# A change to a kernel

A Trainium2 kernel in Tile for eight cores. Each change is traced through the code before it is run; then its result is given, and at the end why.

## The inputs

From the reference program:

~~~python
kernel_name = 'mk_adj_preln_d1_adj_512_30dd0a'
_drawn_inputs = setup_float32
def setup_float32(seed: int = 0):
    np.random.seed(seed)
    _w = jnp.asarray
    def _rec_inputs():
        import jax
        import jax.numpy as jnp
        _gk = jax.random.key(0)
        x = -0.0002928 + 1 * jax.random.normal(jax.random.fold_in(_gk, 1), (16, 1024, 512), jnp.float32)
        _a = jax.random.bernoulli(jax.random.fold_in(_gk, 2), 0.03125, (1024, 1024))
        _af = _a.astype(jnp.float32)
        adj = _af
        return x, adj
    x, adj = _rec_inputs()
    def _L0_gnn_setup():
        import jax, jax.numpy as jnp
        import numpy as np
        B, N, D, H = (4, 2048, 512, 8)
        HD = D // H
        key = jax.random.key(0)
        ks = jax.random.split(key, 10)
        x = jax.random.normal(ks[0], (B, N, D), dtype=jnp.float32)
        adj = (jax.random.uniform(ks[1], (N, N)) < 0.1).astype(jnp.float32)
        s = 1.0 / np.sqrt(D)
        Wq = jax.random.normal(ks[2], (D, D), dtype=jnp.float32) * s
        Wk = jax.random.normal(ks[3], (D, D), dtype=jnp.float32) * s
        Wv = jax.random.normal(ks[4], (D, D), dtype=jnp.float32) * s
        Wo = jax.random.normal(ks[5], (D, D), dtype=jnp.float32) * s
        bq = jnp.zeros((D,), jnp.float32)
        bk = jnp.zeros((D,), jnp.float32)
        bv = jnp.zeros((D,), jnp.float32)
        bo = jnp.zeros((D,), jnp.float32)
        return {'x': x, 'adj': adj, 'Wq': Wq, 'bq': bq, 'Wk': Wk, 'bk': bk, 'Wv': Wv, 'bv': bv, 'Wo': Wo, 'bo': bo}
    _L0_gnn_all = _L0_gnn_setup()
    _L0_gnn_in = {k: v for k, v in _L0_gnn_all.items() if k in ('Wq', 'bq', 'Wk', 'bk', 'Wv', 'bv', 'Wo', 'bo', )}
    del _L0_gnn_all
    return {
        "x": x,
        "adj": adj,
        "L0_gnn_Wq": _L0_gnn_in["Wq"],
        "L0_gnn_bq": _L0_gnn_in["bq"],
        "L0_gnn_Wk": _L0_gnn_in["Wk"],
        "L0_gnn_bk": _L0_gnn_in["bk"],
        "L0_gnn_Wv": _L0_gnn_in["Wv"],
        "L0_gnn_bv": _L0_gnn_in["bv"],
        "L0_gnn_Wo": _L0_gnn_in["Wo"],
        "L0_gnn_bo": _L0_gnn_in["bo"],
    }
def setup_float32(seed=0):
    import zlib
    import numpy as np
    out = dict(_drawn_inputs(seed))
    spreads = {'L0_gnn_bq': (0.0, 0.8),
     'L0_gnn_bk': (0.0, 0.8),
     'L0_gnn_bv': (0.0, 0.1),
     'L0_gnn_bo': (0.0, 0.1)}
    factors = {}
    for name, (base, spread) in spreads.items():
        noise = np.random.default_rng([zlib.crc32(name.encode()), seed]).standard_normal(out[name].shape)
        drawn = base * np.exp(spread * noise) if base else spread * noise
        out[name] = jnp.asarray(drawn.astype(out[name].dtype))
    for name, factor in factors.items():
        out[name] = (out[name] * factor).astype(out[name].dtype)
    return out
def setup_inputs():
    return {k: jnp.asarray(v).astype(jnp.bfloat16) for k, v in setup_float32(0).items()}
~~~

## The kernel

This version passes the check below.

~~~python
from contextlib import ExitStack
from concourse import bass, mybir
from concourse.libnrt import PhysicalAddress, get_dma_mask_from_physical, logical_to_physical_core_id
from concourse.masks import make_identity
AF = mybir.ActivationFunctionType
ALU = mybir.AluOpType
F32 = mybir.dt.float32
BF = mybir.dt.bfloat16
ET = mybir.EngineType
P = 128
H = 8
D = 512
N = 1024
GROUP = [list(range(8))]
def input_shard_spec():
    return {}
SAFE = 8 * 70.0
TINY = 1e-36
class Filler:
    def __init__(self, name, cost, release, deadline, fn, after=()):
        self.name, self.cost, self.release, self.deadline, self.fn, self.after = name, cost, release, deadline, fn, after
        self.slot = None
        self.lead = 2 if name[0] == "t" else 1
def place(fill, ng, load):
    left = list(fill)
    credit = 0
    def ready(f):
        return not any(f in o.after for o in left)
    for g in range(ng - 1, -1, -1):
        credit = min(credit, load) + load
        while True:
            forced = [f for f in left if f.release >= g and f.deadline >= g and ready(f)]
            cand = [f for f in left if f.deadline >= g and ready(f)]
            if forced:
                c = max(forced, key=lambda f: (f.deadline >= 10 ** 5, f.deadline, fill.index(f)))
            elif cand and credit > 0:
                c = max(cand, key=lambda f: (f.release, fill.index(f)))
            else:
                break
            c.slot = g if c.release <= g else c.release
            left.remove(c)
            credit -= c.cost if c.slot == g else 0
            for p in c.after:
                p.deadline = min(p.deadline, c.slot - (c.slot < ng) * p.lead)
    for f in left:
        f.slot = -1
def exact_softmax_path(tc, ins, out, bad):
    nc = tc.nc
    x, adj = ins["x"], ins["adj"]
    with tc.If(bad != 0):
        with tc.sbuf_pool(name="fc", bufs=1) as fc, tc.sbuf_pool(name="fw", bufs=2) as fw, \
                tc.psum_pool(name="fs", bufs=2) as fs, tc.psum_pool(name="fm", bufs=2) as fm:
            idn = fc.tile([P, P], BF, name="f_idn")
            make_identity(nc, idn[:])
            mhalf = fc.tile([P, 1], F32, name="f_mhalf")
            nc.gpsimd.memset(mhalf[:], -0.5)
            W = {}
            bias = {}
            for n in "qkvo":
                W[n] = fc.tile([P, 4, D], BF, name=f"f_W{n}")
                nc.sync.dma_start(out=W[n][:], in_=ins[f"L0_gnn_W{n}"][:, :].rearrange("(c p) d -> p c d", p=P))
                bias[n] = fc.tile([P, D], BF, name=f"f_b{n}")
                nc.sync.dma_start(out=bias[n][:], in_=ins[f"L0_gnn_b{n}"][:].partition_broadcast(P))
            neg = fc.tile([P, 8, N], F32, name="f_neg")
            for i in range(8):
                ab = fw.tile([P, N], BF, name="f_ab", tag="f_p")
                nc.sync.dma_start(out=ab[:], in_=adj[i * P:(i + 1) * P, :])
                nc.vector.tensor_scalar(neg[:, i, :], ab[:], -1.0, 1.0, ALU.mult, ALU.add)
                nc.vector.tensor_scalar(neg[:, i, :], neg[:, i, :], -1e9, None, ALU.mult)
            xt = fc.tile([P, 8, D], BF, name="f_xt")
            hT = fc.tile([P, 4, N], BF, name="f_hT")
            qT = fc.tile([P, 4, N], BF, name="f_qT")
            kT = fc.tile([P, 4, N], BF, name="f_kT")
            V = fc.tile([P, 8, D], BF, name="f_V")
            def flip(dst, src, n):
                w = fm.tile([P, 1024], BF, name="f_w", tag="f_w")
                for c in range(n):
                    nc.tensor.transpose(w[:, c * P:(c + 1) * P], src[:, c * P:(c + 1) * P], idn[:])
                nc.scalar.copy(dst, w[:, 0:n * P].rearrange("p (c k) -> p c k", c=n))
            def linear(n, i):
                w = fm.tile([P, D], F32, name="f_w", tag="f_w")
                for c in range(4):
                    nc.tensor.matmul(w[:], hT[:, c, i * P:(i + 1) * P], W[n][:, c, :], start=(c == 0), stop=(c == 3))
                return w
            with tc.For_i(0, 16, 1) as bi:
                nc.sync.dma_start(out=xt[:], in_=x[bass.ds(bi, 1), :, :].rearrange("o (t p) d -> p (o t) d", p=P))
                for i in range(8):
                    st = fw.tile([P, 6], F32, name="f_st")
                    mv = fw.tile([P, 2], F32, name="f_mv")
                    hn = fw.tile([P, D], BF, name="f_hn")
                    nc.vector.bn_stats(st[:], xt[:, i, :])
                    nc.vector.bn_aggr(mv[:], st[:])
                    nc.vector.tensor_scalar(mv[:, 1:2], mv[:, 1:2], 1e-5, None, ALU.add)
                    nc.gpsimd.tensor_tensor(mv[:, 1:2], mv[:, 1:2], mhalf[:], ALU.pow)
                    nc.vector.tensor_scalar(hn[:], xt[:, i, :], mv[:, 0:1], mv[:, 1:2], ALU.subtract, ALU.mult)
                    nc.vector.tensor_scalar(hn[:], hn[:], 0.0, None, ALU.max)
                    flip(hT[:, :, i * P:(i + 1) * P], hn, 4)
                for i in range(8):
                    for n, dst in (("q", qT), ("k", kT)):
                        r = fw.tile([P, D], BF, name="f_r", tag="f_hn")
                        nc.vector.tensor_tensor(r[:], linear(n, i)[:], bias[n][:], ALU.add)
                        flip(dst[:, :, i * P:(i + 1) * P], r, 4)
                    nc.vector.tensor_tensor(V[:, i, :], linear("v", i)[:], bias["v"][:], ALU.add)
                for i in range(8):
                    at = fw.tile([P, D], BF, name="f_at")
                    for h in range(H):
                        rows, c = slice(64 * (h % 2), 64 * (h % 2) + 64), h // 2
                        s = fs.tile([P, N], F32, name="f_s")
                        for j in range(2):
                            nc.tensor.matmul(s[:, j * 512:j * 512 + 512], qT[rows, c, i * P:(i + 1) * P],
                                             kT[rows, c, j * 512:j * 512 + 512], start=True, stop=True)
                        sc = fw.tile([P, N], F32, name="f_sc")
                        nc.vector.scalar_tensor_tensor(sc[:], s[:], 0.125, neg[:, i, :], ALU.mult, ALU.add)
                        nm = fw.tile([P, 1], F32, name="f_nm")
                        nc.vector.tensor_reduce(nm[:], sc[:], mybir.AxisListType.X, ALU.max)
                        nc.vector.tensor_scalar(sc[:], sc[:], nm[:], None, ALU.subtract)
                        z = fw.tile([P, 1], F32, name="f_z")
                        p = fw.tile([P, N], BF, name="f_p", tag="f_p")
                        nc.scalar.activation(p[:], sc[:], AF.Exp, accum_out=z[:])
                        pT = fw.tile([P, 8, P], BF, name="f_pT")
                        flip(pT[:], p, 8)
                        o = fm.tile([P, 64], F32, name="f_o", tag="f_w")
                        for j in range(8):
                            nc.tensor.matmul(o[:], pT[:, j, :], V[:, j, h * 64:h * 64 + 64],
                                             start=(j == 0), stop=(j == 7))
                        nc.vector.reciprocal(z[:], z[:])
                        nc.vector.tensor_scalar(at[:, h * 64:h * 64 + 64], o[:], z[:], None, ALU.mult)
                    aT = fw.tile([P, 4, P], BF, name="f_aT")
                    flip(aT[:], at, 4)
                    w = fm.tile([P, D], F32, name="f_w", tag="f_w")
                    for c in range(4):
                        nc.tensor.matmul(w[:], aT[:, c, :], W["o"][:, c, :], start=(c == 0), stop=(c == 3))
                    xb = fw.tile([P, D], F32, name="f_xb")
                    nc.gpsimd.tensor_tensor(xb[:], xt[:, i, :], bias["o"][:], ALU.add)
                    r = fw.tile([P, D], BF, name="f_res")
                    nc.vector.tensor_tensor(r[:], w[:], xb[:], ALU.add)
                    nc.sync.dma_start(out=out[bass.ds(bi, 1), i * P:(i + 1) * P, :].rearrange("o p d -> p (o d)"), in_=r[:])
def kernel(tc, ins, outs):
    nc = tc.nc
    x, adj, out = ins["x"], ins["adj"], outs[0]
    units = [(0, 0, 512), (0, 512, 512), (1, 0, 512), (1, 512, 256), (1, 768, 256)]
    NE = 16
    ND = 12
    WARM = 80
    with ExitStack() as es0:
        flg = es0.enter_context(tc.sbuf_pool(name="flg", bufs=1))
        badi = flg.tile([1, 1], mybir.dt.int32, name="badi")
        fast_path(tc, ins, out, units, NE, ND, WARM, badi)
        bad = nc.values_load(badi[0:1, 0:1], min_val=0, max_val=P)
        exact_softmax_path(tc, ins, out, bad)
def fast_path(tc, ins, out, units, NE, ND, WARM, badi):
    nc = tc.nc
    x, adj = ins["x"], ins["adj"]
    with ExitStack() as es:
        cst = es.enter_context(tc.sbuf_pool(name="cst", bufs=1))
        big = es.enter_context(tc.sbuf_pool(name="big", bufs=1))
        ptp = es.enter_context(tc.sbuf_pool(name="ptp", bufs=10))
        drp = es.enter_context(tc.tile_pool(name="drp", bufs=1, space=bass.MemoryType.DRAM))
        wk = es.enter_context(tc.sbuf_pool(name="wk", bufs=4))
        sps = es.enter_context(tc.psum_pool(name="sps", bufs=3))
        wps = es.enter_context(tc.psum_pool(name="wps", bufs=2))
        pid = nc.sync.partition_id()
        idn = cst.tile([P, P], BF, name="idn")
        make_identity(nc, idn[:])
        mhalf = cst.tile([P, 1], F32, name="mhalf")
        nc.gpsimd.memset(mhalf[:], -0.5)
        land = drp.tile([ND, 8, P, D], BF, name="land")
        xt = [big.tile([P, 8, D], BF, name=f"xt{b}", tag=f"xt{b}") for b in range(2)]
        hn = {}
        hT = [big.tile([P, 4, N], BF, name=f"hT{b}", tag=f"hT{b}") for b in range(2)]
        qT = [big.tile([P, 4, N], BF, name=f"qT{b}", tag=f"qT{b}") for b in range(2)]
        kT = [big.tile([P, 4, N], BF, name=f"kT{b}", tag=f"kT{b}") for b in range(2)]
        va = [big.tile([P, 8, H, 65], BF, name=f"va{b}") for b in range(2)]
        adjT = big.tile([P, 8, N], BF, name="adjT")
        W = {n: cst.tile([P, 4, D], BF, name=f"W{n}") for n in "qkvo"}
        bqk = cst.tile([12, P], BF, name="bqk")
        bqkT = cst.tile([P, 12], F32, name="bqkT")
        bvb = cst.tile([P, 4, P], BF, name="bvb")
        cvec = cst.tile([P, D], F32, name="cvec")
        bo = cst.tile([P, D], BF, name="bo")
        def wsrc(n):
            return ins[f"L0_gnn_W{n}"][:, :].rearrange("(c p) d -> p c d", p=P)
        ones = cst.tile([P, 1], BF, name="ones")
        onesm = cst.tile([P, P], BF, name="onesm")
        sel = cst.tile([P, 2], F32, name="sel")
        gates = cst.tile([P, 18], F32, name="gates")
        ak = [cst.tile([P, 4], F32, name=f"ak{b}") for b in range(2)]
        aq0 = cst.tile([P, 2], F32, name="aq0")
        gsc = cst.tile([P, 2], F32, name="gsc")
        ok = cst.tile([P, 4], F32, name="ok")
        nc.gpsimd.memset(onesm[:], 1.0)
        nc.gpsimd.memset(sel[:], 0.0)
        nc.gpsimd.memset(sel[0:64, 0:1], 1.0)
        nc.gpsimd.memset(sel[64:128, 1:2], 1.0)
        nc.gpsimd.memset(gates[:], 1.0)
        okall = cst.tile([P, 8], F32, name="okall")
        land_ok = cst.tile([P, 8], F32, name="land_ok")
        nc.gpsimd.memset(ones[:], 1.0)
        nc.gpsimd.memset(okall[:], 1.0)
        nc.gpsimd.memset(land_ok[:], 1.0)
        myadj = wk.tile([P, N], BF, name="myadj", bufs=1)
        def xsrc(b):
            return x[bass.ds(pid * 2 + b, 1), :, :].rearrange("o n d -> (o n) d")
        nc.scalar.dma_start(out=bqk[0:4, :], in_=ins["L0_gnn_bq"][:].rearrange("(c p) -> c p", p=P))
        nc.scalar.dma_start(out=bqk[4:8, :], in_=ins["L0_gnn_bk"][:].rearrange("(c p) -> c p", p=P))
        nc.scalar.dma_start(out=bqk[8:12, :], in_=ins["L0_gnn_bv"][:].rearrange("(c p) -> c p", p=P))
        xs0 = xsrc(0)
        for i in range(4):
            if i == 2:
                nc.sync.dma_start(out=W["k"][:], in_=wsrc("k"))
                nc.sync.dma_start(out=W["q"][:], in_=wsrc("q"))
            nc.sync.dma_start(out=xt[0][:, 2 * i:2 * i + 2, :],
                              in_=xs0[256 * i:256 * i + 256, :].rearrange("(t p) d -> p t d", p=P))
        nc.sync.dma_start_transpose(out=adjT[:, :, 0:512], in_=adj[0:512, :])
        nc.sync.dma_start(out=W["v"][:], in_=wsrc("v"))
        nc.sync.dma_start(out=bo[:], in_=ins["L0_gnn_bo"][:].partition_broadcast(P))
        nc.sync.dma_start(out=xt[1][:], in_=xsrc(1).rearrange("(t p) d -> p t d", p=P))
        nc.sync.dma_start_transpose(out=adjT[:, :, 512:1024], in_=adj[512:1024, :])
        nc.sync.dma_start(out=W["o"][:], in_=wsrc("o"))
        nc.sync.dma_start(out=myadj[:], in_=adj[bass.ds(pid * P, P), :])
        for b in range(2):
            nc.gpsimd.memset(va[b][:, :, :, 64:65], 1.0)
        rstd = {}
        def ln_stats(b, i2):
            mv = wk.tile([P, 2, 2], F32, name="mv", tag="mv")
            rs = wk.tile([P, 2, 1], F32, name="rs", tag="rs")
            for t in range(2):
                st = wk.tile([P, 6], F32, name="st", tag="st")
                nc.vector.bn_stats(st[:], xt[b][:, 2 * i2 + t, :])
                nc.vector.bn_aggr(mv[:, t, :], st[:])
            nc.vector.tensor_scalar(rs[:], mv[:, :, 1:2], 1e-5, None, ALU.add)
            nc.gpsimd.tensor_tensor(rs[:], rs[:], mhalf[:].unsqueeze(1).to_broadcast([P, 2, 1]), ALU.pow)
            rstd[b, i2] = mv, rs
        def ln_norm(b, i2):
            mv, rs = rstd[b, i2]
            for t in range(2):
                i = 2 * i2 + t
                hn[b, i] = wk.tile([P, D], BF, name="hn", tag="hn", bufs=4)
                nc.vector.tensor_scalar(hn[b, i][:], xt[b][:, i, :], mv[:, t, 0:1], rs[:, t, :],
                                        ALU.subtract, ALU.mult)
        def ln_norm1(i2):
            ln_norm(1, i2)
            for i in (2 * i2, 2 * i2 + 1):
                nc.vector.tensor_scalar(hn[1, i][:], hn[1, i][:], 0.0, None, ALU.max)
                nc.sync.dma_start_transpose(out=hT[1][:, :, i * P:(i + 1) * P], in_=hn[1, i][:])
        def wtile(dt=F32):
            return wps.tile([P, 512 if dt == F32 else 1024], dt, name="w", tag="w")
        def transpose_h(b, i2):
            w = wtile(BF)
            wv = w[:].rearrange("p (t c k) -> p t c k", t=2, c=4)
            for t in range(2):
                for c in range(4):
                    nc.tensor.transpose(wv[:, t, c, :], hn[b, 2 * i2 + t][:, c * P:(c + 1) * P], idn[:])
            o = hT[b][:, :, 256 * i2:256 * i2 + 256].rearrange("p c (t k) -> p t c k", t=2)
            if i2 < 2:
                nc.scalar.activation(o, wv, AF.Relu)
            else:
                nc.vector.tensor_scalar(o, wv, 0.0, None, ALU.max)
        def proj_qk(b, which, c, half):
            dst = qT if which == "q" else kT
            w = wtile()
            for kc in range(4):
                nc.tensor.matmul(w[:], W[which][:, kc, c * P:(c + 1) * P], hT[b][:, kc, half * 512:half * 512 + 512],
                                 start=(kc == 0), stop=(kc == 3))
            o = dst[b][:, c, half * 512:half * 512 + 512]
            if which == "q":
                nc.scalar.activation(o, w[:], AF.Identity, bias=bqkT[:, c:c + 1])
            else:
                nc.scalar.copy(o, w[:])
            return w
        AX = mybir.AxisListType.X
        prods = {}
        def amax(dst, src):
            nc.vector.tensor_reduce(dst, src, AX, ALU.max, apply_absolute_value=True)
        def bound_a(b, pr, half):
            if half == 0:
                amax(ak[b][:, pr:pr + 1], kT[b][:, pr, :])
            aq = wk.tile([P, 1], F32, name="aq", tag="aq")
            amax(aq[:], qT[b][:, pr, half * 512:half * 512 + 512])
            prod(b, pr, aq[:], (b, pr, half))
        def prod(b, pr, aq, key):
            prods[key] = wk.tile([P, 2], BF, name="prod", tag="prod")
            nc.vector.tensor_scalar(prods[key][:], sel[:], ak[b][:, pr:pr + 1], aq, ALU.mult, ALU.mult)
        def gate(key, idx):
            w = wtile()
            nc.tensor.matmul(w[:, 0:2], onesm[:], prods[key][:], start=True, stop=True)
            g2 = wk.tile([P, 2], F32, name="g2", tag="g2")
            nc.vector.tensor_scalar(g2[:], w[:, 0:2], SAFE, None, ALU.is_le, ALU.min, accum_out=gates[:, idx:idx + 1])
        def bound_b(b, pr, half):
            idx = 8 * b + 2 * pr + half
            gate((b, pr, half), idx)
            q = qT[b][:, pr, half * 512:half * 512 + 512]
            nc.vector.tensor_scalar(q, q, gates[:, idx:idx + 1], None, ALU.mult)
        def first_bound(wk_ps, wq_ps):
            amax(ak[0][:, 0:1], wk_ps[:])
            amax(aq0[:, 0:1], wq_ps[:])
            amax(aq0[:, 1:2], bqkT[:, 0:1])
            nc.vector.tensor_tensor(aq0[:, 0:1], aq0[:, 0:1], aq0[:, 1:2], ALU.add)
            prod(0, 0, aq0[:, 0:1], "s0")
            gate("s0", 16)
            nc.vector.tensor_scalar(gsc[:, 0:1], gates[:, 16:17], 0.125, None, ALU.mult)
        def second_bound():
            amax(aq0[:, 1:2], kT[0][:, 0, 512:1024])
            nc.vector.tensor_tensor(ak[0][:, 0:1], ak[0][:, 0:1], aq0[:, 1:2], ALU.max)
            prod(0, 0, aq0[:, 0:1], "s1")
        def second_gate():
            gate("s1", 0)
            nc.vector.tensor_scalar(gsc[:, 1:2], gates[:, 0:1], 0.125, None, ALU.mult)
        def proj_v(b, i):
            w = wtile()
            for kc in range(4):
                nc.tensor.matmul(w[:], hT[b][:, kc, i * P:(i + 1) * P], W["v"][:, kc, :],
                                 start=(kc == 0), stop=(kc == 3))
            nc.scalar.copy(va[b][:, i, :, 0:64], w[:].rearrange("p (h e) -> p h e", h=H))
        pts = {}
        masks = []
        def mask():
            if masks:
                eng, pt, m = masks.pop(0)
                eng.tensor_tensor(pt[:], pt[:], m, ALU.mult)
        attn = {}
        mine = {}
        def s_batch(u, pr, j):
            b, q0, qb = units[u]
            nk = 512 // qb
            for t in range(2):
                s = sps.tile([P, 2, nk, qb], F32, name="s", tag="s")
                pt = ptp.tile([P, 2, nk, qb], BF, name="pt", tag="pt", bufs=20)
                kt0 = (2 * j + t) * nk
                for kk in range(nk):
                    for h in range(2):
                        r = slice(64 * h, 64 * h + 64)
                        nc.tensor.matmul(s[:, h, kk, :], kT[b][r, pr, (kt0 + kk) * P:(kt0 + kk + 1) * P],
                                         qT[b][r, pr, q0:q0 + qb], start=True, stop=True)
                sc = gsc[:, j // 2:j // 2 + 1] if (u, pr) == (0, 0) else 0.125
                nc.scalar.activation(pt[:], s[:], AF.Exp, scale=sc)
                m = adjT[:, kt0:kt0 + nk, q0:q0 + qb].unsqueeze(1).to_broadcast([P, 2, nk, qb])
                eng = nc.gpsimd if j < 2 and t == 0 and (u, pr) != (0, 0) else nc.vector
                masks.append((eng, pt, m))
                pts[u, pr, 2 * j + t] = pt
        def av(u, pr, h):
            b, q0, qb = units[u]
            nk = 512 // qb
            nq = qb // P
            if u not in attn:
                attn[u] = wk.tile([P, nq, D], BF, name="attn", tag="attn", bufs=3)
            w = wtile()
            wv = w[:, 0:nq * 65].rearrange("p (q e) -> p q e", e=65)
            hd = 2 * pr + h
            for qt in range(nq):
                for kt in range(8):
                    pt = pts[u, pr, kt // nk]
                    nc.tensor.matmul(wv[:, qt, :], pt[:, h, kt % nk, qt * P:(qt + 1) * P], va[b][:, kt, hd, :],
                                     start=(kt == 0), stop=(kt == 7))
            rz = wk.tile([P, 4, 1], F32, name="rz", tag="rz")
            nc.vector.tensor_scalar(rz[:, 0:nq, :], wv[:, :, 64:65], TINY, None, ALU.max)
            nc.vector.reciprocal(rz[:, 0:nq, :], rz[:, 0:nq, :])
            nc.vector.tensor_tensor(attn[u][:, :, hd * 64:hd * 64 + 64], wv[:, :, 0:64],
                                    rz[:, 0:nq, :].to_broadcast([P, nq, 64]), ALU.mult)
        def out_bias():
            nc.gpsimd.tensor_copy(bvb[:], bqkT[:, 8:12].unsqueeze(2).to_broadcast([P, 4, P]))
            w = wtile()
            for c in range(4):
                nc.tensor.matmul(w[:], bvb[:, c, :], W["o"][:, c, :], start=(c == 0), stop=(c == 3))
            nc.vector.tensor_tensor(cvec[:], w[:], bo[:], ALU.add)
        def trans_o(u, qt):
            aT = wk.tile([P, 4, P], BF, name="aT", tag="aT", bufs=3)
            w = wtile(BF)
            wv = w[:, 0:512].rearrange("p (c k) -> p c k", c=4)
            for c in range(4):
                nc.tensor.transpose(wv[:, c, :], attn[u][:, qt, c * P:(c + 1) * P], idn[:])
            if u == len(units) - 1:
                nc.scalar.copy(aT[:], wv)
            else:
                nc.vector.tensor_copy(aT[:], wv)
            aTs[u, qt] = aT
        aTs = {}
        def proj_o(u, qt, e):
            b, q0, qb = units[u]
            ti = q0 // P + qt
            mn = big.tile([P, D], BF, name=f"mine{e}")
            xb = wk.tile([P, D], F32, name="xb", tag="xb", bufs=2)
            nc.gpsimd.tensor_tensor(xb[:], xt[b][:, ti, :], cvec[:], ALU.add)
            w = wtile()
            for c in range(4):
                nc.tensor.matmul(w[:], aTs[u, qt][:, c, :], W["o"][:, c, :], start=(c == 0), stop=(c == 3))
            nc.vector.tensor_tensor(mn[:], w[:], xb[:], ALU.add)
            ob = out.rearrange("(r b) (t p) d -> b t r p d", b=2, p=P)[b, ti]
            for arm in tc.SwitchCoreId([ET.Pool, ET.SP], n=256):
                rank = arm.logical % 8
                base = arm.logical - rank
                dst = logical_to_physical_core_id(base, arm.node_id_4)
                sem = cc.sems[e % ND]
                if rank == 0:
                    if e == 0:
                        cc.wait_entry_barrier(synchronizes=[land[:]])
                    if e == ND:
                        cc.wait_entry_barrier(synchronizes=[t[:] for t in land2] + [land_ok[:]])
                    nc.sync.dma_start(out=ob[0], in_=mn[:])
                    tot = 0
                    for r in range(1, 8):
                        src = logical_to_physical_core_id(base + r, arm.node_id_4)
                        tot += bin(get_dma_mask_from_physical(src, arm.pa.phys)).count("1")
                    if e < ND:
                        cc.wait_inc(sem, tot, acquire=[land[e]])
                        nc.sync.dma_start(out=ob[1:8], in_=land[e, 1:8])
                    else:
                        cc.wait_inc(sem, tot, acquire=[land2[e - ND][:]])
                        nc.sync.dma_start(out=ob[1:8].rearrange("r p d -> p r d"), in_=land2[e - ND][:, 1:8])
                else:
                    pa = PhysicalAddress.from_phys(dst, node_id=arm.node_id_4)
                    to = land[e, rank] if e < ND else land2[e - ND][:, rank, :]
                    cc.remote_dma(to, mn[:], remote_sem=sem, pid=pa.pnc, routing_id=pa.rid,
                                  dma_engine_mask=get_dma_mask_from_physical(arm.pa.phys, dst))
            sent.append(e)
        sent = []
        def check_adj():
            sq = wk.tile([P, N], BF, name="sq", bufs=1)
            nc.gpsimd.tensor_tensor(sq[:], myadj[:], myadj[:], ALU.mult)
            return sq
        def send_ok():
            nc.vector.tensor_reduce(ok[:, 3:4], gates[:], AX, ALU.min)
            nc.vector.tensor_reduce(ok[:, 0:1], ok[:, 1:4], AX, ALU.min)
            for arm in tc.SwitchCoreId([ET.Pool], n=256):
                rank = arm.logical % 8
                base = arm.logical - rank
                dst = logical_to_physical_core_id(base, arm.node_id_4)
                sem = cc.sems[NE - ND]
                if rank == 0:
                    tot = 0
                    for r in range(1, 8):
                        src = logical_to_physical_core_id(base + r, arm.node_id_4)
                        tot += bin(get_dma_mask_from_physical(src, arm.pa.phys)).count("1")
                    cc.wait_inc(sem, tot, acquire=[land_ok[:]])
                    nc.gpsimd.tensor_copy(okall[:, 1:8], land_ok[:, 1:8])
                    nc.gpsimd.tensor_copy(okall[:, 0:1], ok[:, 0:1])
                else:
                    pa = PhysicalAddress.from_phys(dst, node_id=arm.node_id_4)
                    cc.remote_dma(land_ok[:, rank:rank + 1], ok[:, 0:1], remote_sem=sem, pid=pa.pnc, routing_id=pa.rid,
                                  dma_engine_mask=get_dma_mask_from_physical(arm.pa.phys, dst))
        def count_bad():
            mn = wk.tile([P, 1], F32, name="mnok", bufs=1)
            bd = wk.tile([P, 1], BF, name="bd", bufs=1)
            nc.vector.tensor_reduce(mn[:], okall[:], mybir.AxisListType.X, ALU.min)
            nc.vector.tensor_scalar(bd[:], mn[:], 0.5, None, ALU.is_lt)
            w = wtile()
            nc.tensor.matmul(w[0:1, 0:1], bd[:], ones[:], start=True, stop=True)
            nc.vector.tensor_copy(badi[:], w[0:1, 0:1])
        gaps = [(u, pr, j) for u in range(len(units)) for pr in range(4) for j in range(4 if units[u][2] == 512 else 2)]
        first = {}
        last = {}
        for i, (u, pr, j) in enumerate(gaps):
            first.setdefault((u, pr), i)
            last[u, pr] = i
        ng = len(gaps)
        fill = []
        SL = 263
        FAR = 10 ** 6
        def add(name, cost, rel, dl, fn, after=()):
            f = Filler(name, cost, rel, dl, fn, after)
            fill.append(f)
            return f
        unit0 = {0: 0, 1: 2}
        vf = {}
        for b in range(2):
            fu = unit0[b]
            rel = 0 if b == 0 else first[fu - 1, 0] - 4
            for pr in range(4):
                g = first[fu, pr]
                kf = {}
                for half in range(2):
                    if (b, pr, half) != (0, 0, 0):
                        kf[half] = add(f"k{b}{pr}{half}", 4 * SL, rel, max(g - 4 + 4 * half, 0) if (b, pr) == (0, 0) else g - 4, lambda b=b, pr=pr, half=half: proj_qk(b, "k", pr, half))
                if (b, pr) != (0, 0):
                    kf[2] = add(f"q{b}{pr}0", 4 * SL, rel, g - 4, lambda b=b, pr=pr: proj_qk(b, "q", pr, 0))
                if (b, pr) == (0, 0):
                    add("A000", 0, 1, 1, second_bound)
                    add("B000", 60, 1, 1, second_gate)
                else:
                    a = add(f"A{b}{pr}0", 0, rel, g - 3, lambda b=b, pr=pr: bound_a(b, pr, 0), list(kf.values()))
                    add(f"B{b}{pr}0", 60, rel, g - 2, lambda b=b, pr=pr: bound_b(b, pr, 0), [a])
                g = first[fu + 1, pr]
                kf = add(f"q{b}{pr}1", 4 * SL, rel, g - 4, lambda b=b, pr=pr: proj_qk(b, "q", pr, 1))
                a = add(f"A{b}{pr}1", 0, rel, g - 3, lambda b=b, pr=pr: bound_a(b, pr, 1), [kf])
                add(f"B{b}{pr}1", 60, rel, g - 2, lambda b=b, pr=pr: bound_b(b, pr, 1), [a])
            vf[b] = [add(f"v{b}{i}", 4 * SL, rel + i // 4, FAR, lambda b=b, i=i: proj_v(b, i)) for i in range(8)]
        add("bias", 4 * SL, 12, 14, out_bias)
        avs = {}
        e = 0
        for u, (b, q0, qb) in enumerate(units):
            nq = qb // P
            for pr in range(4):
                for h in range(2):
                    avs[u, pr, h] = add(f"av{u}{pr}{h}", nq * 8 * 33, last[u, pr] + 2, last[u, pr] + 4,
                                        lambda u=u, pr=pr, h=h: av(u, pr, h), vf[b])
            for qt in range(nq):
                t = add(f"t{u}{qt}", 4 * 66, last[u, 3] + 3, FAR, lambda u=u, qt=qt: trans_o(u, qt),
                        [avs[u, pr, h] for pr in range(4) for h in range(2)])
                step = 3 if u < 2 else 2
                tail = u == len(units) - 1
                rl = last[u, 3] + 4 + step * qt * (not tail)
                add(f"o{u}{qt}", 4 * SL, rl, FAR if tail else rl + step - 1, lambda u=u, qt=qt, e=e: proj_o(u, qt, e), [t])
                e += 1
        order = [f for f in fill if f.release >= ng]
        for f in order:
            if f.name[0] == "o":
                fill.remove(f)
                fill.append(f)
        load = sum(f.cost for f in fill if f.release < ng) / ng
        place(fill, ng, load)
        slots = {}
        for f in fill:
            slots.setdefault(min(f.slot, ng), []).append(f)
        with tc.manual_schedule(engines={ET.PE, ET.Activation, ET.DVE}), ExitStack() as es2:
            def warm(n):
                t = sps.tile([P, 2, 1, 512], F32, name="s", tag="s")
                for i in range(n):
                    nc.tensor.matmul(t[:, i % 2, 0, 0:P], idn[:], idn[:], start=True, stop=True)
            warm(56)
            w = wtile(BF)
            nc.tensor.transpose(w[:, 0:12], bqk[:], idn[0:12, 0:12])
            nc.scalar.copy(bqkT[:], w[:, 0:12])
            ln_stats(0, 0)
            ln_stats(0, 1)
            ln_norm(0, 0)
            transpose_h(0, 0)
            warm(8)
            ln_norm(0, 1)
            transpose_h(0, 1)
            warm(8)
            ln_stats(0, 2)
            ln_stats(0, 3)
            w0 = proj_qk(0, "k", 0, 0)
            w1 = proj_qk(0, "q", 0, 0)
            ln_norm(0, 2)
            ln_norm(0, 3)
            first_bound(w0, w1)
            transpose_h(0, 2)
            transpose_h(0, 3)
            pre = {2 * i2 + 3: [lambda i2=i2: ln_stats(1, i2)] for i2 in range(4)}
            pre.update({2 * i2 + 4: [lambda i2=i2: ln_norm1(i2)] for i2 in range(4)})
            cc = None
            land2 = []
            checked = []
            for f in slots.get(-1, []):
                f.fn()
            for i, (u, pr, j) in enumerate(gaps):
                if len(sent) == ND and not land2:
                    es2.pop_all().close()
                    land2 += [big.tile([P, 8, D], BF, name=f"land2{t}", tag=f"{t}0") for t in ("xt", "hT", "qT", "kT")]
                    cc = es2.enter_context(tc.collective(replica_groups=GROUP, shared_outs=[t[:] for t in land2] + [land_ok[:]], sems=NE - ND + 1, alternate_barrier_sems=True))
                if i == 14:
                    cc = es2.enter_context(tc.collective(replica_groups=GROUP, shared_outs=[land[:]], sems=ND, alternate_barrier_sems=True))
                if i == 16:
                    sq = check_adj()
                if i == 24:
                    nc.vector.tensor_tensor(sq[:], sq[:], myadj[:], ALU.is_equal)
                    nc.vector.tensor_reduce(ok[:, 1:2], sq[:], AX, ALU.min)
                    nc.vector.tensor_reduce(ok[:, 2:3], myadj[:], AX, ALU.max)
                if len(sent) > ND and i > 59 and not checked:
                    checked.append(i)
                    send_ok()
                late = len(masks)
                s_batch(u, pr, j)
                todo = [f.fn for f in slots.get(i, [])]
                for fn in pre.get(i, []):
                    fn()
                if i == ng - 1:
                    late = len(masks)
                while late or todo:
                    while late and (i == ng - 1):
                        mask()
                        late -= 1
                    if late:
                        mask()
                        late -= 1
                    if todo:
                        todo.pop(0)()
            while masks:
                mask()
            for f in slots.get(ng, []):
                f.fn()
            count_bad()
~~~

## The check

Each version is built for the chip and then run in the instruction-level simulator with its race detector on. The run must end, and the outputs must be finite and agree with the reference within bounds. A version can fail by a data race, a semaphore race, a deadlock, NaN or inf, wrong values, a read of memory that it has not written, or a refusal by the build. The simulator fills memory that was never written with NaN and refuses most reads of bytes that still belong to an earlier tile. Tile gives a tile its slot at its first write; tiles of one tag take their slots in the order in which the code first writes them, while other ready work may be reordered; a deadlock over slots is found when the kernel is built.

## Change 1, to the kernel above

~~~diff
--- before.py
+++ after.py
@@ -20,7 +20,7 @@
     def __init__(self, name, cost, release, deadline, fn, after=()):
         self.name, self.cost, self.release, self.deadline, self.fn, self.after = name, cost, release, deadline, fn, after
         self.slot = None
-        self.lead = 2 if name[0] == "t" else 1
+        self.lead = 2 if name[0] in "tA" else 1
 def place(fill, ng, load):
     left = list(fill)
     credit = 0
@@ -297,6 +297,7 @@
             amax(aq0[:, 1:2], bqkT[:, 0:1])
             nc.vector.tensor_tensor(aq0[:, 0:1], aq0[:, 0:1], aq0[:, 1:2], ALU.add)
             prod(0, 0, aq0[:, 0:1], "s0")
+        def first_gate():
             gate("s0", 16)
             nc.vector.tensor_scalar(gsc[:, 0:1], gates[:, 16:17], 0.125, None, ALU.mult)
         def second_bound():
@@ -320,22 +321,28 @@
                 eng.tensor_tensor(pt[:], pt[:], m, ALU.mult)
         attn = {}
         mine = {}
-        def s_batch(u, pr, j):
+        def s_batch(u, pr, j, mid=None):
             b, q0, qb = units[u]
             nk = 512 // qb
+            ss = []
             for t in range(2):
                 s = sps.tile([P, 2, nk, qb], F32, name="s", tag="s")
-                pt = ptp.tile([P, 2, nk, qb], BF, name="pt", tag="pt", bufs=20)
+                ss.append(s)
                 kt0 = (2 * j + t) * nk
                 for kk in range(nk):
                     for h in range(2):
                         r = slice(64 * h, 64 * h + 64)
                         nc.tensor.matmul(s[:, h, kk, :], kT[b][r, pr, (kt0 + kk) * P:(kt0 + kk + 1) * P],
                                          qT[b][r, pr, q0:q0 + qb], start=True, stop=True)
+            if mid:
+                mid()
+            for t in range(2):
+                pt = ptp.tile([P, 2, nk, qb], BF, name="pt", tag="pt", bufs=20)
+                kt0 = (2 * j + t) * nk
                 sc = gsc[:, j // 2:j // 2 + 1] if (u, pr) == (0, 0) else 0.125
-                nc.scalar.activation(pt[:], s[:], AF.Exp, scale=sc)
+                nc.scalar.activation(pt[:], ss[t][:], AF.Exp, scale=sc)
                 m = adjT[:, kt0:kt0 + nk, q0:q0 + qb].unsqueeze(1).to_broadcast([P, 2, nk, qb])
-                eng = nc.gpsimd if j < 2 and t == 0 and (u, pr) != (0, 0) else nc.vector
+                eng = nc.gpsimd if j == 0 and t == 0 and (u, pr) != (0, 0) and u < len(units) - 1 else nc.vector
                 masks.append((eng, pt, m))
                 pts[u, pr, 2 * j + t] = pt
         def av(u, pr, h):
@@ -374,13 +381,16 @@
             else:
                 nc.vector.tensor_copy(aT[:], wv)
             aTs[u, qt] = aT
+            b, q0, qb = units[u]
+            xbs[u, qt] = wk.tile([P, D], F32, name="xb", tag="xb", bufs=4)
+            nc.gpsimd.tensor_tensor(xbs[u, qt][:], xt[b][:, q0 // P + qt, :], cvec[:], ALU.add)
         aTs = {}
+        xbs = {}
         def proj_o(u, qt, e):
             b, q0, qb = units[u]
             ti = q0 // P + qt
             mn = big.tile([P, D], BF, name=f"mine{e}")
-            xb = wk.tile([P, D], F32, name="xb", tag="xb", bufs=2)
-            nc.gpsimd.tensor_tensor(xb[:], xt[b][:, ti, :], cvec[:], ALU.add)
+            xb = xbs[u, qt]
             w = wtile()
             for c in range(4):
                 nc.tensor.matmul(w[:], aTs[u, qt][:, c, :], W["o"][:, c, :], start=(c == 0), stop=(c == 3))
@@ -470,18 +480,17 @@
                 kf = {}
                 for half in range(2):
                     if (b, pr, half) != (0, 0, 0):
-                        kf[half] = add(f"k{b}{pr}{half}", 4 * SL, rel, max(g - 4 + 4 * half, 0) if (b, pr) == (0, 0) else g - 4, lambda b=b, pr=pr, half=half: proj_qk(b, "k", pr, half))
+                        kf[half] = add(f"k{b}{pr}{half}", 4 * SL, rel, max(g - 4 + 4 * half, 0) if (b, pr) == (0, 0) else max(g - 6, 0), lambda b=b, pr=pr, half=half: proj_qk(b, "k", pr, half))
                 if (b, pr) != (0, 0):
-                    kf[2] = add(f"q{b}{pr}0", 4 * SL, rel, g - 4, lambda b=b, pr=pr: proj_qk(b, "q", pr, 0))
+                    kf[2] = add(f"q{b}{pr}0", 4 * SL, rel, max(g - 6, 0), lambda b=b, pr=pr: proj_qk(b, "q", pr, 0))
                 if (b, pr) == (0, 0):
                     add("A000", 0, 1, 1, second_bound)
-                    add("B000", 60, 1, 1, second_gate)
                 else:
-                    a = add(f"A{b}{pr}0", 0, rel, g - 3, lambda b=b, pr=pr: bound_a(b, pr, 0), list(kf.values()))
+                    a = add(f"A{b}{pr}0", 0, rel, g - 4 + (g == 4), lambda b=b, pr=pr: bound_a(b, pr, 0), list(kf.values()))
                     add(f"B{b}{pr}0", 60, rel, g - 2, lambda b=b, pr=pr: bound_b(b, pr, 0), [a])
                 g = first[fu + 1, pr]
-                kf = add(f"q{b}{pr}1", 4 * SL, rel, g - 4, lambda b=b, pr=pr: proj_qk(b, "q", pr, 1))
-                a = add(f"A{b}{pr}1", 0, rel, g - 3, lambda b=b, pr=pr: bound_a(b, pr, 1), [kf])
+                kf = add(f"q{b}{pr}1", 4 * SL, rel, g - 6, lambda b=b, pr=pr: proj_qk(b, "q", pr, 1))
+                a = add(f"A{b}{pr}1", 0, rel, g - 4, lambda b=b, pr=pr: bound_a(b, pr, 1), [kf])
                 add(f"B{b}{pr}1", 60, rel, g - 2, lambda b=b, pr=pr: bound_b(b, pr, 1), [a])
             vf[b] = [add(f"v{b}{i}", 4 * SL, rel + i // 4, FAR, lambda b=b, i=i: proj_v(b, i)) for i in range(8)]
         add("bias", 4 * SL, 12, 14, out_bias)
@@ -535,6 +544,7 @@
             ln_norm(0, 2)
             ln_norm(0, 3)
             first_bound(w0, w1)
+            mids = {0: first_gate, 2: second_gate}
             transpose_h(0, 2)
             transpose_h(0, 3)
             pre = {2 * i2 + 3: [lambda i2=i2: ln_stats(1, i2)] for i2 in range(4)}
@@ -561,7 +571,7 @@
                     checked.append(i)
                     send_ok()
                 late = len(masks)
-                s_batch(u, pr, j)
+                s_batch(u, pr, j, mids.get(i))
                 todo = [f.fn for f in slots.get(i, [])]
                 for fn in pre.get(i, []):
                     fn()
~~~

### Trace

1. The hunks, in diff order.
 - `Filler.lead`: names starting with "A" now get 2, so an A filler sits at least two slots before its B. Host-side schedule only.
 - `first_bound` splits: `gate("s0", 16)` and the `gsc[:, 0:1]` write become `first_gate`. This touches the `w`, `g2` and `prod` tags.
 - `s_batch`: both `s` tiles are filled first, then `mid()`, then both exps. It touches `sps` (bufs=3) and `pt` (20). The Pool mask now runs only for j == 0, t == 0 and units before the last.
 - `trans_o` now writes `xbs[u, qt]`, with tag `xb` going from 2 to 4 buffers; `proj_o` only reads it.
 - Deadlines: k/q move to g - 6 and A to g - 4 (with +1 at g == 4); filler `B000` goes.
 - `mids = {0: first_gate, 2: second_gate}` is passed to `s_batch`.

2. Is there space for 4096 more bytes? In bytes per partition:
 - flg 32.
 - cst: W 16384, cvec 2048, bvb 1024, bo 1024, idn/onesm/bqk 768, small tiles 480; total 21728.
 - big: xt, hT, qT, kT, adjT and the sixteen `mine` tiles at 16384 each, va 16640; total 114944. `land2` reuses tags.
 - pt 20 × 2048 = 40960.
 - wk: attn 12288, xb 8192, hn 4096, aT 3072, myadj and sq 4096, small tags 960; total 32704.
 
 The sum is 210368. The Trainium skill's SBUF page gives about 208 KiB usable, 212992. It fits by about 2,500 bytes. PSUM stays 3 × 2 + 2 × 1 = 8 banks.

3. Can the new `s_batch` stall on `sps`? One batch takes two of three slots. The next batch's first `s` takes the third slot; its second reuses the first slot, whose exp precedes it on ScalarE. With `mid`, PE order is s matmuls, gate matmul; VectorE then writes `gsc`, and ScalarE reads it. None waits for something later on its own engine. The gate's `w` slot follows tiles evacuated by earlier VectorE or ScalarE instructions. This closes.

4. Who writes what the mids read? `prods["s0"]` comes from `first_bound`, before the loop. `prods["s1"]` comes from `second_bound` (`A000`, release 1, deadline 1, so slot 1), and the second gate runs in gap 2. `sc = gsc[:, j // 2:...]` first reads column 1 at j = 2, after that `mid`. `kT` columns 512 onward come from `k001` in slot 0. All are in order.

5. The new deadlines reshape `place`, and tags `prod` (4 buffers), `aT` (3), `xb` (4), `attn` (3) and `pt` (20) depend on the order. Is any overfilled? The costs below ng: 30 q/k, 16 v, 1 bias and 14 o at 1052; 14 t at 264; av 32736; 15 B at 60. The sum 101504 / 64 gives load 1586. The backward walk starts:
 - g=63: `av42*`, `av41*`; 62: `o31`; 61: `av40*`; 60: `o30`, `t31`; 58: `t30`, `o23`; 57: `av33*`, `av32*`.
 - 56: `o22`, `t23`; 54: `o21`, `t22`; 52: `o20`, `t21`, `B131`; 50: `t20`, `A131`, `B121`; 48: `A121`, `q131`, `B111`.
 - 46: `o13`, `q121`, `A111`, `B101`; 44: `t13`, `A101`, `q111`; 42: `q101`, `B130`; 40: `o11`, `A130`; 39: `av20*`.

6. The middle is denser. The v1 fillers take 38 to 32, and `q130`, `k131`, `k130` take 32, 29 and 28. At g=25 credit is 1408 and there is no av or o left, so `B120`, `B110`, `B100` and `B031` all land there. With lead 2, their A fillers all land at 23. That puts four `prod` tiles live at once, from slot 23 to slot 25. Is there a fifth? `A130` is at 40, slot 24 holds only `o01` and `t02`, and B021 is earlier than 22. Exactly four fit the tag's four buffers.

7. The earlier end: `q120`, `k121`, `k120` at 22; `q110`, `k111` at 20; `k110` at 19; `q100` 17, `k101` 16, `k100` 13. Then `B021`, `B011`, `B001` land at 12 and their A fillers at 10. `B030` is at 10 and `A030` at 8. In slot 10 the fill order is A001, A011, A021, B030, so A030's product plus three is four again, and B030 frees one. `q021`, `q011`, `q001` are at 9. This fits with no spare buffer.

8. The front: v0 in 6 to 3, `q030` at 2, `A000`, `k031` and `k030` at 1. At g=0 `B020` and `B010` are forced, which gives `A010` and `A020` deadline -2. `forced` and `cand` refuse a deadline below g, and their producers stay unready, so all eight of `k01*`, `q010`, `A010`, `k02*`, `q020`, `A020` get slot -1. Are they lost? `for f in slots.get(-1, []): f.fn()` runs them before the loop, in fill order: k, k, q, A each time. `hT[0]` is complete by then. Live products are s0, A010, A020, three; `first_gate` and slot 0's B fillers free them.

9. Could a half-1 bound read `ak` before its half-0 writer? A010 and A020 are at -1, A011 and A021 at 10; A030 at 8, A031 at 23; A001 at 10 follows A000 at 1. For b=1 the half-0 bounds are at 23 and 40, the half-1 ones at 44 to 50. Every B is at most g - 2, ahead of the batch that reads its q.

10. Other tags. `pt`: av00 at 7 with batches 0 to 7 gives 16 tiles; av10 at 23 gives 16; never above 20. `attn`: unit 0 spans 7–28, unit 1 23–44, unit 2 39–56, unit 3 from 53: two live. `aT` and `xb`: t00 19/o00 21, t01 22/o01 24, t02 24/o02 26, t03 28/o03 30; the tail runs t40, t41, o40, o41. At most two or so are live, under 3 and 4.

11. Does the moved `xb` read something late? `cvec` is written by `out_bias` in slot 14; the first `trans_o` is slot 19. `xt[0]` is last read by t13 at 44, before `land2` takes tag `xt0` at gap 59, after `o23`. The operands are SBUF only, legal for GpSimd. The masks moved to VectorE touch SBUF too, and their queue order before the avs is unchanged.

12. The first b=1 projection is slot 13; `ln_norm1(3)` and its transposes are issued at gap 10. `send_ok` runs at gap 61, after all gates have been written by 52.

13. Weighing. The riskiest new accesses are the clustered `prod` tiles at slots 23 and 10: four live in four buffers, closed by the B fillers at 25 and at 10/12. Next are the roughly 2,500 bytes of SBUF margin and the unprinted builder's handling of Pool order. No ordering, value or legality fault was found, so the forecast is a pass.

Verdict before the run: it passes the check (chance of passing: 84 in 100).

### Result

The version passed the check.

## Why change 1 passed

A near version deadlocked:

~~~text
concourse.bass_interp.DeadlockException: Deadlock detected!
Tile w_354 (needed by I-355, InstMatmult from kernel.py::253) is waiting for a slot of tag 'w' (without tag= or offset=, a tile's tag is its name) of pool 'wps' (bufs=2); all of that tag's slots are held by w_334, w_340.
If the tiles on a line above must be live at the same time, raise bufs= for their tag or give some of them another tag.
Core 0, ins I-356, InstMatmult from kernel.py::253 deadlocked waiting for instruction I-355, InstMatmult from kernel.py::253 to start in instruction I-356
[cut]
~~~

From that version to this one:

~~~diff
--- before.py
+++ after.py
@@ -298,4 +298,5 @@
             nc.vector.tensor_tensor(aq0[:, 0:1], aq0[:, 0:1], aq0[:, 1:2], ALU.add)
             prod(0, 0, aq0[:, 0:1], "s0")
+        def first_gate():
             gate("s0", 16)
             nc.vector.tensor_scalar(gsc[:, 0:1], gates[:, 16:17], 0.125, None, ALU.mult)
@@ -543,5 +544,6 @@
             ln_norm(0, 2)
             ln_norm(0, 3)
-            mids = {0: lambda: first_bound(w0, w1), 2: second_gate}
+            first_bound(w0, w1)
+            mids = {0: first_gate, 2: second_gate}
             transpose_h(0, 2)
             transpose_h(0, 3)
~~~

The easiest place to break was the two-slot `w` tag (`wps`, bufs=2). `w0 = proj_qk(0, "k", 0, 0)` and `w1 = proj_qk(0, "q", 0, 0)` fill both slots. Besides their ScalarE evacuations, their last readers are `amax(ak[0][:, 0:1], wk_ps[:])` and `amax(aq0[:, 0:1], wq_ps[:])` in `first_bound`.

The passing version calls `first_bound(w0, w1)` before `transpose_h(0, 2)`, so both slots come free first. Only `gate("s0", 16)` and the `gsc[:, 0:1]` write after it move into the batch. The gate reads an SBUF product, `prods["s0"]`, and asks for a fresh `w`.

The near version put all of `first_bound` in `mids[0]`, after both transposes. Its message shows w_354 waiting at line 253. Counted back from the diff's line 298, that is the `nc.tensor.transpose` line of `transpose_h`. The earlier calls of `transpose_h` follow only tiles that ScalarE evacuates, so the waiting tile is that of `transpose_h(0, 2)`, and the two holders, w_334 and w_340, are the two `w` tiles claimed just before it, w0 and w1. PE, Activation and DVE follow the written order under `manual_schedule`. The transposes wait for a slot, the `nc.vector.tensor_scalar` that evacuates them waits for the transposes, and the freeing `amax` reads stand behind it on VectorE.

The rule comes from the message and the code: a slot is reused only after its tile's last reader, so under `manual_schedule`, with all of the tag's slots held and their last readers on engines that it lists, some holder's last reader must be written ahead of the work on its engine that waits for the next claimant.

The trace in hindsight. The forecast was right. Step 4 came nearest, with "`prods["s0"]` comes from `first_bound`, before the loop", and step 3 covered the gate's slot. Neither noted that w0 and w1 fill both `w` slots until `first_bound` reads them, so the main risk was only partly closed.

Step 6 is false in "there is no av or o left" at g=25: `av10*`, `o01` and `o00`, among others, are still unplaced, but their deadlines lie below 25. The slots it derives, and the four live `prod` tiles, recount correctly. Step 1's "at least two slots before its B" does not hold for `A010` and `A020`: as step 8 finds, they run at -1 with their B fillers in slot 0, which is still in order.

The SBUF total of 210368 bytes also recounts. The result settles the doubts about space and about the full `prod` tag as far as the check goes; behaviour on a chip is not run.

To carry over. When code that reads a PSUM tile is deferred under a manual schedule, check that the tile's last reader still precedes the claim on its tag that needs its slot; here the gate, which reads an SBUF product, could move past the transposes, and the two `amax` reads of w0 and w1 could not.
